# A change to a kernel

A Trainium2 kernel in Tile for eight cores. Each change is traced through the code before it is run; then its result is given, and at the end why.

## The inputs

From the reference program:

~~~python
kernel_name = 'mk_decoder_preln_d1_seqx_r8_6a9439'
~~~

The reference program's inputs, by name, type and shape, before any split over the cores:

~~~text
x: bfloat16 [4, 256, 128]
ctx_1024: bfloat16 [4, 64, 128]
L0_attn_w_qkv: bfloat16 [128, 384]
L0_attn_ln_w: bfloat16 [128]
L0_attn_w_proj: bfloat16 [128, 128]
L0_xattn_ln_gamma: bfloat16 [128]
L0_xattn_ln_beta: bfloat16 [128]
L0_xattn_w_q: bfloat16 [128, 1024]
L0_xattn_w_kv: bfloat16 [128, 2048]
L0_xattn_w_out: bfloat16 [1024, 128]
L0_xattn_b_out: bfloat16 [128]
L0_xattn_gate: bfloat16 [1]
L0_ffn_router_w: bfloat16 [16, 128]
L0_ffn_bias: bfloat16 [16]
L0_ffn_gate_w: bfloat16 [16, 128, 128]
L0_ffn_up_w: bfloat16 [16, 128, 128]
L0_ffn_down_w: bfloat16 [16, 128, 128]
L0_ffn_sh_gate_w: bfloat16 [128, 256]
L0_ffn_sh_up_w: bfloat16 [128, 256]
L0_ffn_sh_down_w: bfloat16 [256, 128]
~~~

## The kernel

This version passes the check below.

~~~python
import ml_dtypes
import numpy as np
import concourse.bass as bass
import concourse.tile as tile
from concourse import mybir
DP = ("core_a", "core_b", "hbm")
F32 = mybir.dt.float32
F32R = mybir.dt.float32r
F16 = mybir.dt.float16
BF = mybir.dt.bfloat16
I32 = mybir.dt.int32
ALU = mybir.AluOpType
ACT = mybir.ActivationFunctionType
AX = mybir.AxisListType
def input_shard_spec():
    return {
        "x": (("core_a", "core_b"), "hbm", None),
        "ctx_1024": (("core_a", "core_b"), None, None),
    }
def _consts():
    p = np.arange(128)
    mask_t = np.where((p[:, None] % 32) > np.arange(32)[None, :], -1e30, 0.0)
    mask_s = np.where(np.arange(32)[None, :] > (p[:, None] % 32), -1e30, 0.0)
    ones_bd = (p[:, None] // 32 == (np.arange(128)[None, :] // 8) % 4).astype(np.float64)
    blk2 = (p[:, None] // 64 == np.arange(2)[None, :]).astype(np.float64)
    c = np.concatenate([mask_t, mask_s, ones_bd, blk2], axis=1)
    return np.ascontiguousarray(c.astype(ml_dtypes.bfloat16))
def kernel(tc: tile.TileContext, ins: dict, outs: list) -> None:
    nc = tc.nc
    sp = nc.sync
    P = 128
    cst = nc.inline_tensor(_consts(), name="kconsts")
    low = nc.inline_tensor(
        np.ascontiguousarray(np.broadcast_to(np.r_[-2.0 - np.arange(16) * 2.0**-19, 3e38], (128, 17)).astype(np.float32)), name="klow"
    )
    with tc.sbuf_pool(name="sb", bufs=1) as sb, tc.psum_pool(name="ps", bufs=1) as ps:
        def st(shape, dt, name):
            return sb.tile(list(shape), dt, name=name)
        def bank(i, shape, dt, name):
            return ps.tile(list(shape), dt, name=name, tag="b%d" % i)
        mine = st([P, 128], BF, "mine")
        every = st([P, 8, 128], BF, "every")
        ET = mybir.EngineType
        with tc.manual_schedule(engines={ET.PE, ET.DVE, ET.Activation, ET.Pool, ET.SP}):
            _body(tc, nc, ins, st, bank, cst, low, mine)
        with tc.collective(replica_groups=[list(range(8))], shared_outs=[every[:]], sems=1) as cc:
            (recv,) = cc.sems
            cc.remote_dma_broadcast_einops(every[:], mine[:], remote_sem=recv, repeat="R (q i) f -> S (R q) i f", sizes={"i": 8})
            cc.wait_inc(recv, 16, acquire=[every[:]])
        sp.dma_start(out=outs[0][:, :, :].flatten_outer_dims().rearrange("(p i) f -> p i f", i=8), in_=every[:])
def _body(tc, nc, ins, st, bank, cst, low, mine):
    P = 128
    pe, act, dve, pool, sp = nc.tensor, nc.scalar, nc.vector, nc.gpsimd, nc.sync
    x_sb = st([P, 128], BF, "x_sb")
    wqkv = st([P, 384], BF, "wqkv")
    ctx = st([64, 128], BF, "ctx")
    cs_t = st([P, 194], BF, "cs_t")
    lnw = st([P, 128], BF, "lnw")
    wkv = st([P, 2048], BF, "wkv")
    wq2 = st([P, 1024], BF, "wq2")
    wp = st([P, 128], BF, "wp")
    wo2 = st([P, 8, 128], BF, "wo2")
    gb = st([P, 2], BF, "gb")
    gate = st([P, 1], BF, "gate")
    bo = st([1, 128], BF, "bo")
    rw = st([16, 128], BF, "rw")
    rbias = st([P, 16], BF, "rbias")
    masked = st([P, 17], F32, "masked")
    gw = st([P, 18, 128], BF, "gw")
    uw = st([P, 18, 128], BF, "uw")
    dw = st([P, 18, 128], BF, "dw")
    sp.dma_start(out=x_sb[:], in_=ins["x"][:, :, :].flatten_outer_dims())
    act.dma_start(out=wqkv[:], in_=ins["L0_attn_w_qkv"][:, :])
    sp.dma_start(out=ctx[:], in_=ins["ctx_1024"][:, :, :].flatten_outer_dims())
    act.dma_start(out=lnw[:], in_=ins["L0_attn_ln_w"][:].unsqueeze(0).broadcast_to([P, 128]))
    sp.dma_start(out=cs_t[:], in_=cst[:, :])
    sp.dma_start(out=wkv[:], in_=ins["L0_xattn_w_kv"][:, :])
    sp.dma_start(out=wq2[:], in_=ins["L0_xattn_w_q"][:, :])
    sp.dma_start(out=wp[:], in_=ins["L0_attn_w_proj"][:, :])
    sp.dma_start(out=wo2[:], in_=ins["L0_xattn_w_out"][:, :].rearrange("(j p) n -> p j n", p=128))
    sp.dma_start(out=gw[:, 16:18, :], in_=ins["L0_ffn_sh_gate_w"][:, :].rearrange("d (s f) -> d s f", s=2))
    sp.dma_start(out=uw[:, 16:18, :], in_=ins["L0_ffn_sh_up_w"][:, :].rearrange("d (s f) -> d s f", s=2))
    sp.dma_start(out=gw[:, 0:16, :], in_=ins["L0_ffn_gate_w"][:, :, :].rearrange("e d f -> d e f"))
    sp.dma_start(out=uw[:, 0:16, :], in_=ins["L0_ffn_up_w"][:, :, :].rearrange("e d f -> d e f"))
    sp.dma_start(out=dw[:, 16:18, :], in_=ins["L0_ffn_sh_down_w"][:, :].rearrange("(s f) d -> f s d", s=2))
    sp.dma_start(out=dw[:, 0:16, :], in_=ins["L0_ffn_down_w"][:, :, :].rearrange("e f d -> f e d"))
    ident_t = st([P, 128], BF, "ident")
    id16_t = st([P, 128], F16, "id16")
    onesf = st([P, 128], BF, "onesf")
    kh = st([P, 4, 136], F16, "kh")
    kl = st([P, 4, 136], F16, "kl")
    vh = st([P, 128], F16, "vh")
    vl = st([P, 128], F16, "vl")
    sel = st([P, 4, 4, 32], F16, "sel")
    qh = st([P, 4, 160], F16, "qh")
    ql = st([P, 4, 160], F16, "ql")
    dve.memset(onesf[:], 1.0)
    pool.affine_select(
        out=ident_t[:], in_=onesf[:], pattern=[[-1, 128]], compare_op=ALU.is_equal, fill=0.0, base=0, channel_multiplier=1
    )
    pool.tensor_copy(id16_t[:], ident_t[:])
    ident, id16, ones = ident_t[:], id16_t[:], onesf[:]
    c5 = st([P, 4], F32, "c5")
    dve.memset(c5[:, 1:2], 1e-10)
    dve.memset(c5[:, 2:3], -0.5)
    for t in (kh, qh, kl, ql):
        dve.memset(t[:].rearrange("p a x -> p (a x)").bitcast(F32), 0.0)
    dve.tensor_copy(sel[:], id16_t[:].rearrange("p (g k) -> p g k", k=32).unsqueeze(2).broadcast_to([P, 4, 4, 32]))
    pool.dma_start(out=gb[:, 0:1], in_=ins["L0_xattn_ln_gamma"][:].unsqueeze(1))
    pool.dma_start(out=gb[:, 1:2], in_=ins["L0_xattn_ln_beta"][:].unsqueeze(1))
    pool.dma_start(out=gate[:], in_=ins["L0_xattn_gate"][:].unsqueeze(0).broadcast_to([P, 1]))
    w2 = st([P, 128], F32, "w2")
    pool.tensor_tensor(out=w2[:], in0=lnw[:], in1=lnw[:], op=ALU.mult)
    pool.dma_start(out=bo[:], in_=ins["L0_xattn_b_out"][:].unsqueeze(0))
    pool.dma_start(out=rw[:], in_=ins["L0_ffn_router_w"][:, :])
    pool.dma_start(out=rbias[:], in_=ins["L0_ffn_bias"][:].unsqueeze(0).broadcast_to([P, 16]))
    pool.dma_start(out=masked[:], in_=low[:, :])
    mask_t = cs_t[:, 0:32]
    mask_s = cs_t[:, 32:64]
    ones_bd = cs_t[:, 64:192]
    blk2 = cs_t[:, 192:194]
    act.preload_act_table_set("natural_log_exp_and_others")
    def kview(t):
        return t[:, :, 0:128].rearrange("p a (r e) -> p a r e", e=32)[:, :, :, 0:8]
    def qview(t):
        return t[:, :, 0:32]
    def kflat(t, a):
        return t[:].rearrange("p a x -> p (a x)")[:, a * 128:(a + 1) * 128]
    x1t = bank(5, [P, 128], F32, "x1")
    x1 = x1t[:]
    fill_rhs = ones.unsqueeze(1).broadcast_to([P, 2, 128])
    wcount = [0]
    def warm(n, b, m=128):
        t = bank(b, [P, 256], F32, "warm%d" % wcount[0])
        wcount[0] += 1
        for k in range(n):
            pe.matmul(t[0:m, :], ones[:, 0:m], fill_rhs, start=True, stop=True)
    warm(8, 7)
    xT_ps = bank(0, [P, 128], BF, "xT_ps")
    pe.transpose(xT_ps[:], x_sb[:], ident)
    xT = st([P, 128], BF, "xT")
    dve.tensor_copy(xT[:], xT_ps[:])
    warm(1, 7)
    cs_ps = bank(2, [P, 384], F32, "cs_ps")
    csb = st([P, 384], F32, "csb")
    qkv = bank(1, [P, 384], F32, "qkv")
    sl = [slice(128, 256), slice(0, 128), slice(256, 384)]
    for i in range(2):
        pe.matmul(cs_ps[:, sl[i]], ones, wqkv[:, sl[i]], start=True, stop=True)
    for i in range(3):
        pe.matmul(qkv[:, sl[i]], xT[:], wqkv[:, sl[i]], start=True, stop=True)
    cs2_ps = bank(4, [P, 128], F32, "cs2_ps")
    pe.matmul(cs2_ps[:], ones, wqkv[:, sl[2]], start=True, stop=True)
    act.copy(csb[:, sl[0]], cs_ps[:, sl[0]])
    act.copy(csb[:, sl[1]], cs_ps[:, sl[1]])
    act.copy(csb[:, sl[2]], cs2_ps[:])
    pe.matmul(x1, ident, x_sb[:], start=True, stop=False, skip_group_check=True)
    cT_ps = bank(6, [P, 64], BF, "cT_ps")
    pe.transpose(cT_ps[:], ctx[:], ident[0:64, 0:64])
    cT = st([P, 64], BF, "cT")
    ST = bank(3, [P, 512], F32, "ST")
    pe.matmul(ST[:], ident, mask_t.unsqueeze(1).broadcast_to([P, 16, 32]), start=True, stop=False)
    warm(4, 7)
    stt = st([P, 6], F32, "stt")
    mv = st([P, 2], F32, "mv")
    nmu = st([P, 1], F32, "nmu")
    epsp = st([P, 1], F32, "epsp")
    qk = st([P, 2, 128], F32, "qk")
    ss = st([P, 3], F32, "ss")
    junk = st([P, 2, 128], F32, "junk")
    dve.bn_stats(stt[:], x_sb[:])
    dve.bn_aggr(mv[:], stt[:])
    dve.tensor_scalar(out=nmu[:], in0=mv[:, 0:1], scalar1=-1.0, scalar2=None, op0=ALU.mult)
    dve.tensor_scalar(out=epsp[:], in0=mv[:, 1:2], scalar1=1e-5, scalar2=1e-6, op0=ALU.add, op1=ALU.mult)
    dve.tensor_scalar(out=ss[:, 2:3], in0=mv[:, 1:2], scalar1=1e-5, scalar2=128.0 * (1.0 - 1e-6), op0=ALU.add, op1=ALU.mult)
    dve.scalar_tensor_tensor(out=qk[:, 1, :], in0=csb[:, 128:256], scalar=nmu[:], in1=qkv[:, 128:256], op0=ALU.mult, op1=ALU.add)
    act.activation(out=junk[:, 1, :], in_=qk[:, 1, :], func=ACT.Square, accum_out=ss[:, 1:2])
    dve.scalar_tensor_tensor(out=qk[:, 0, :], in0=csb[:, 0:128], scalar=nmu[:], in1=qkv[:, 0:128], op0=ALU.mult, op1=ALU.add)
    dve.scalar_tensor_tensor(
        out=junk[:, 0, :], in0=qk[:, 0, :], scalar=1.0, in1=qk[:, 0, :], op0=ALU.mult, op1=ALU.mult, accum_out=ss[:, 0:1]
    )
    lns = st([P, 3], F32, "lns")
    rqk = st([P, 3], F32, "rqk")
    act.activation(out=lns[:], in_=ss[:], func=ACT.Ln, bias=epsp[:], scale=1.0 / 128)
    act.activation(out=rqk[:], in_=lns[:], func=ACT.Exp, scale=-0.5)
    kw = st([P, 128], F32, "kw")
    vc = st([P, 128], F32, "vc")
    dve.scalar_tensor_tensor(out=kw[:], in0=qk[:, 1, :], scalar=float(8.0**-0.5), in1=w2[:], op0=ALU.mult, op1=ALU.mult)
    dve.scalar_tensor_tensor(out=vc[:], in0=csb[:, 256:384], scalar=nmu[:], in1=qkv[:, 256:384], op0=ALU.mult, op1=ALU.add)
    kr = "p (r a d) -> p a r d"
    qr = "p (r e) -> p r e"
    kw_v = kw[:].rearrange(kr, r=4, a=4)
    q_v = qk[:, 0, :].rearrange(qr, r=4)
    dve.tensor_scalar(out=kview(kh), in0=kw_v, scalar1=rqk[:, 1:2], scalar2=None, op0=ALU.mult)
    act.activation(out=qview(qh), in_=q_v, func=ACT.Copy, scale=rqk[:, 0:1])
    kn = st([P, 128], F32, "kn")
    qn = st([P, 128], F32, "qn")
    act.activation(out=qn[:], in_=qk[:, 0, :], func=ACT.Copy, scale=rqk[:, 0:1])
    dve.tensor_scalar(out=kn[:], in0=kw[:], scalar1=rqk[:, 1:2], scalar2=None, op0=ALU.mult)
    dve.tensor_tensor(out=kview(kl), in0=kn[:].rearrange(kr, r=4, a=4), in1=kview(kh), op=ALU.subtract)
    pool.tensor_tensor(out=qview(ql), in0=qn[:].rearrange(qr, r=4), in1=qview(qh), op=ALU.subtract)
    act.activation(out=vh[:], in_=vc[:], func=ACT.Copy, scale=rqk[:, 2:3])
    def gv(t):
        return t[:].rearrange("p g (a k) -> p a g k", k=32)
    def pv(t, o):
        return t[:, o:o + 4, :].rearrange("p a (g k) -> p a g k", k=32)
    S = bank(1, [P, 512], F32, "S")
    thk_ps = bank(0, [P, 4, 128], F16, "thk_ps")
    thq_ps = bank(4, [P, 4, 128], F16, "thq_ps")
    tlk_ps = bank(2, [P, 4, 128], F16, "tlk_ps")
    kTh = st([P, 4, 128], F16, "kTh")
    qTh_t = st([P, 4, 128], F16, "qTh")
    qTh = [qTh_t[:, g, :] for g in range(4)]
    kTl = st([P, 4, 128], F16, "kTl")
    qTl = st([P, 4, 128], F16, "qTl")
    pe.matmul(S[:], ident, mask_s.unsqueeze(1).broadcast_to([P, 16, 32]), start=True, stop=False)
    warm(3, 7)
    for t, src in ((thk_ps, kh), (thq_ps, qh), (tlk_ps, kl)):
        for a in range(4):
            pe.transpose(t[:, a, :], kflat(src, a), id16)
    dve.tensor_copy(cT[:], cT_ps[:])
    tlq_ps = bank(6, [P, 4, 128], F16, "tlq_ps")
    for a in range(4):
        pe.transpose(tlq_ps[:, a, :], kflat(ql, a), id16)
    dve.tensor_copy(gv(kTh), pv(thk_ps, 0))
    dve.tensor_copy(gv(qTh_t), pv(thq_ps, 0))
    dve.scalar_tensor_tensor(out=vl[:], in0=vc[:], scalar=rqk[:, 2:3], in1=vh[:], op0=ALU.mult, op1=ALU.subtract)
    act.copy(gv(kTl), pv(tlk_ps, 0))
    act.copy(gv(qTl), pv(tlq_ps, 0))
    k2_ps = bank(0, [P, 8, 64], F32, "k2_ps")
    for j in range(8):
        pe.matmul(k2_ps[:, j, :], wkv[:, 128 * j:128 * j + 128], cT[:], start=True, stop=True)
    for g in range(4):
        pe.matmul(S[:, 128 * g:128 * g + 128], qTh[g], kTh[:, g, :], start=False, stop=(g == 3))
    for g in range(4):
        pe.matmul(ST[:, 128 * g:128 * g + 128], kTh[:, g, :], qTh[g], start=False, stop=False)
    vbh = st([P, 4, 128], F16, "vbh")
    vbl = st([P, 4, 128], F16, "vbl")
    def vb_mm(src, dst):
        for g in range(4):
            pe.matmul(dst[:, g, :], sel[:, g, :, :].rearrange("p a k -> p (a k)"), src[:], start=True, stop=True)
    vbh_ps = bank(7, [P, 4, 128], F32, "vbh_ps")
    vb_mm(vh, vbh_ps)
    for g in range(4):
        pe.matmul(ST[:, 128 * g:128 * g + 128], kTl[:, g, :], qTh[g], start=False, stop=False)
    for kt, qt in ((kTh, qTl),):
        for g in range(4):
            pe.matmul(ST[:, 128 * g:128 * g + 128], kt[:, g, :], qt[:, g, :], start=False, stop=False)
    tg = st([P, 2], F32, "tg")
    bt = st([1, 128], F32R, "bt")
    one1 = st([1, 128], F32R, "one1")
    pool.tensor_copy(one1[:], onesf[0:1, :])
    nm = st([P, 16], BF, "nm")
    dve.tensor_reduce(nm[:], S[:].rearrange("p (g k) -> p g k", k=32), axis=AX.X, op=ALU.max, negate=True)
    k2 = st([P, 8, 64], F16, "k2")
    v2 = st([P, 8, 64], F16, "v2")
    act.activation(out=tg[:, 0:1], in_=gate[:], func=ACT.Exp, scale=2.0)
    act.activation(out=k2[:], in_=k2_ps[:], func=ACT.Copy, scale=0.125)
    for g in range(4):
        for a in range(4):
            i = 4 * g + a
            pe.matmul(
                ST[32 * a:32 * a + 32, 128 * g:128 * g + 128],
                nm[:, i:i + 1].broadcast_to([P, 32]),
                ident,
                start=False,
                stop=(g == 3),
            )
    vbl_ps = bank(2, [P, 4, 128], F32, "vbl_ps")
    vb_mm(vl, vbl_ps)
    v2_ps = bank(6, [P, 8, 64], F32, "v2_ps")
    for j in range(8):
        pe.matmul(v2_ps[:, j, :], wkv[:, 1024 + 128 * j:1024 + 128 * j + 128], cT[:], start=True, stop=True)
    PT = st([P, 4, 128], F16, "PT")
    act.activation(out=PT[:].rearrange("p g c -> p (g c)"), in_=ST[:], func=ACT.Exp)
    wqT_ps = bank(1, [P, 4, 128], BF, "wqT_ps")
    wqT2_ps = bank(3, [P, 4, 128], BF, "wqT2_ps")
    for j in range(4):
        pe.transpose(wqT_ps[:, j, :], wq2[:, 128 * j:128 * j + 128], ident)
    wqT = st([P, 8, 128], BF, "wqT")
    dve.tensor_tensor(out=vbh[:], in0=vbh_ps[:], in1=ones_bd.unsqueeze(1).broadcast_to([P, 4, 128]), op=ALU.mult)
    dve.tensor_tensor(out=vbl[:], in0=vbl_ps[:], in1=ones_bd.unsqueeze(1).broadcast_to([P, 4, 128]), op=ALU.mult)
    dve.tensor_scalar(out=tg[:, 0:1], in0=tg[:, 0:1], scalar1=1.0, scalar2=None, op0=ALU.add)
    dve.tensor_copy(wqT[:, 0:4, :], wqT_ps[:])
    dve.reciprocal(tg[:, 1:2], tg[:, 0:1])
    dve.tensor_scalar(out=tg[:, 0:1], in0=tg[:, 1:2], scalar1=-2.0, scalar2=1.0, op0=ALU.mult, op1=ALU.add)
    L_ps = bank(0, [P, 128], F32, "L_ps")
    for r in range(4):
        pe.matmul(
            L_ps[32 * r:32 * r + 32, :], ones_bd[:, 32 * r:32 * r + 32], PT[:, :, 32 * r:32 * r + 32], start=True, stop=True
        )
    rL = st([P, 128], F32, "rL")
    lnL = st([P, 128], F32, "lnL")
    act.activation(out=lnL[:], in_=L_ps[:], func=ACT.Ln)
    act.activation(out=rL[:], in_=lnL[:], func=ACT.Exp, scale=-1.0)
    act.copy(v2[:], v2_ps[:])
    yT = bank(4, [P, 128], F32, "yT")
    for g in range(4):
        for vb, first in ((vbh, True), (vbl, False)):
            for r in range(4):
                o = yT[32 * r:32 * r + 32, 32 * g:32 * g + 32]
                pe.matmul(o, vb[:, g, 32 * r:32 * r + 32], PT[:, g, 32 * r:32 * r + 32], start=first, stop=not first)
    for j in range(4):
        pe.transpose(wqT2_ps[:, j, :], wq2[:, 512 + 128 * j:640 + 128 * j], ident)
    wpr = st([P, 128], F32R, "wpr")
    pool.tensor_copy(wpr[:], wp[:])
    gbf = st([P, 2], F32, "gbf")
    pool.tensor_copy(gbf[:], gb[:])
    gs = st([P, 8], F32, "gs")
    pool.memset(gs[:, 4:8], -3e38)
    th1 = st([P, 17], F32, "th1")
    pool.memset(th1[:, 16:17], 2e-20)
    bias2 = st([P, 4, 2, 4], F32, "bias2")
    bias2v = bias2[:].rearrange("p g d e -> p g (d e)")
    for d in range(2):
        pool.tensor_scalar(
            out=bias2[:, :, d, :], in0=rbias[:].rearrange("p (g e) -> p g e", e=4), scalar1=2.0, scalar2=1.0, op0=ALU.mult, op1=ALU.add
        )
    yn = st([P, 128], F32R, "yn")
    dve.tensor_tensor(out=yn[:], in0=yT[:], in1=rL[:], op=ALU.mult)
    dve.tensor_copy(wqT[:, 4:8, :], wqT2_ps[:])
    dve.tensor_scalar(out=bt[:], in0=bo[:], scalar1=tg[0:1, 0:1], scalar2=None, op0=ALU.mult)
    G = st([P, 2, 512], F16, "G")
    U = st([P, 2, 4, 128], F16, "U")
    gps = [bank(2, [P, 8, 64], F32, "gp0"), bank(0, [P, 8, 64], F32, "gp1")]
    for j in range(4):
        for par in range(2):
            pe.matmul(
                gps[par][:, j, :], wqT[64 * par:64 * par + 64, j, :], k2[64 * par:64 * par + 64, j, :], start=True, stop=True
            )
    pe.matmul(x1, yn[:], wpr[:], start=False, stop=True, skip_group_check=True)
    for j in range(4, 8):
        for par in range(2):
            pe.matmul(
                gps[par][:, j, :], wqT[64 * par:64 * par + 64, j, :], k2[64 * par:64 * par + 64, j, :], start=True, stop=True
            )
    def layer_stats(src, tag):
        s6 = st([P, 6], F32, "s6" + tag)
        m2 = st([P, 2], F32, "m2" + tag)
        dve.bn_stats(s6[:], src)
        dve.bn_aggr(m2[:], s6[:])
        return m2
    ups = [bank(6, [P, 4, 128], F32, "up0"), bank(7, [P, 4, 128], F32, "up1")]
    for par in range(2):
        for j in range(8):
            h2 = j % 2
            pe.matmul(
                ups[par][64 * h2:64 * h2 + 64, j // 2, :],
                v2[64 * par:64 * par + 64, j, :],
                wo2[64 * par:64 * par + 64, j, :],
                start=True,
                stop=True,
            )
    rwT_ps = bank(3, [P, 16], BF, "rwT_ps")
    pe.transpose(rwT_ps[:], rw[:], ident[0:16, 0:16])
    warm(6, 4)
    mv2 = layer_stats(x1, "b")
    ln2 = st([P, 1], F32, "ln2")
    rstd2 = st([P, 1], F32, "rstd2")
    act.activation(out=ln2[:], in_=mv2[:, 1:2], func=ACT.Ln, bias=c5[:, 1:2], scale=1.0 + 1e-5)
    act.activation(out=rstd2[:], in_=ln2[:], func=ACT.Exp, scale=-0.5)
    rwT = st([P, 16], BF, "rwT")
    act.activation(out=rwT[:], in_=rwT_ps[:], func=ACT.Copy, scale=0.5)
    act.copy(G[:, 0, :], gps[0][:].rearrange("p j k -> p (j k)"))
    act.copy(G[:, 1, :], gps[1][:].rearrange("p j k -> p (j k)"))
    act.activation(out=U[:, 0, :, :], in_=ups[0][:], func=ACT.Copy, scale=tg[:, 0:1])
    act.activation(out=U[:, 1, :, :], in_=ups[1][:], func=ACT.Copy, scale=tg[:, 0:1])
    xn2 = st([P, 128], F16, "xn2")
    dve.tensor_scalar(out=xn2[:], in0=x1, scalar1=mv2[:, 0:1], scalar2=rstd2[:], op0=ALU.subtract, op1=ALU.mult)
    xn2_ps = bank(3, [P, 128], F16, "xn2_ps")
    pe.transpose(xn2_ps[:], xn2[:], id16)
    xnT = st([P, 128], F16, "xnT")
    warm(3, 4)
    dve.tensor_scalar(out=xnT[:], in0=xn2_ps[:], scalar1=gbf[:, 0:1], scalar2=gbf[:, 1:2], op0=ALU.mult, op1=ALU.add)
    S2 = [bank(1, [P, 512], F32, "S2a"), bank(4, [P, 512], F32, "S2b")]
    ST2 = [bank(2, [P, 4, 128], F32, "ST2a"), bank(0, [P, 4, 128], F32, "ST2b")]
    for par in range(2):
        pe.matmul(S2[par][:], xnT[:], G[:, par, :], start=True, stop=True)
    for par in range(2):
        for jj in range(4):
            pe.matmul(ST2[par][:, jj, :], G[:, par, 128 * jj:128 * jj + 128], xnT[:], start=(jj == 0), stop=False)
    rs_ps = bank(3, [P, 16], F32, "rs_ps")
    pe.matmul(rs_ps[:], ones, rwT[:], start=True, stop=True)
    nrs = st([P, 16], F32, "nrs")
    act.activation(out=nrs[:], in_=rs_ps[:], func=ACT.Copy, scale=-1.0)
    nm2 = st([P, 2, 8], BF, "nm2")
    PT2 = st([P, 2, 4, 128], F16, "PT2")
    rl = st([P, 16], F16, "rl")
    PN = st([P, 2, 4, 128], F16, "PN")
    l_ps = [None, None]
    rlB = [None, None]
    for par in range(2):
        dve.tensor_reduce(nm2[:, par, :], S2[par][:].rearrange("p (h k) -> p h k", k=64), axis=AX.X, op=ALU.max, negate=True)
        for j in range(8):
            h2 = j % 2
            pe.matmul(
                ST2[par][64 * h2:64 * h2 + 64, j // 2, :],
                nm2[:, par, j:j + 1].broadcast_to([P, 64]),
                ident,
                start=False,
                stop=(j >= 6),
            )
        act.activation(out=PT2[:, par, :, :], in_=ST2[par][:], func=ACT.Exp)
        if par == 0:
            warm(2, 7, 64)
    act.preload_act_table_set("silu_and_others")
    def denominators_mm(par):
        l_ps[par] = bank(3 if par == 0 else 1, [P, 8], F32, "l_ps%d" % par)
        for jj in range(4):
            pe.matmul(l_ps[par][:, 2 * jj:2 * jj + 2], PT2[:, par, jj, :], blk2, start=True, stop=True)
    def recip(par):
        with nc.allow_low_precision(reason="fp16 softmax denominators"):
            dve.reciprocal(rl[:, 8 * par:8 * par + 8], l_ps[par][:])
    def spread(par):
        rlB[par] = bank(6 if par == 0 else 4, [P, 4, 128], F16, "rlB%d" % par)
        for j in range(8):
            h2 = j % 2
            pe.transpose(
                rlB[par][64 * h2:64 * h2 + 64, j // 2, :], rl[:, 8 * par + j:8 * par + j + 1].broadcast_to([P, 64]), id16
            )
    pe.matmul(x1, one1[:], bt[:], start=False, stop=False, skip_group_check=True)
    denominators_mm(0)
    recip(0)
    x1T_t = bank(2, [P, 128], F32, "x1T")
    x1T = x1T_t[:]
    pe.matmul(x1T, x_sb[:], ident, start=True, stop=False)
    pe.matmul(x1T, wpr[:], yn[:], start=False, stop=False)
    pe.matmul(x1T, bt[:], one1[:], start=False, stop=False)
    denominators_mm(1)
    recip(1)
    spread(0)
    warm(1, 7, 64)
    spread(1)
    warm(2, 7, 64)
    dve.tensor_tensor(out=PN[:, 0, :, :], in0=rlB[0][:], in1=PT2[:, 0, :, :], op=ALU.mult)
    dve.tensor_tensor(out=PN[:, 1, :, :], in0=rlB[1][:], in1=PT2[:, 1, :, :], op=ALU.mult)
    def u_mm(par, lo, hi):
        for jj in range(lo, hi):
            pe.matmul(x1, PN[:, par, jj, :], U[:, par, jj, :], start=False, stop=(par == 1 and jj == 3), skip_group_check=True)
    def uT_mm(par, lo, hi):
        for jj in range(lo, hi):
            pe.matmul(x1T, U[:, par, jj, :], PN[:, par, jj, :], start=False, stop=(par == 1 and jj == 3))
    u_mm(0, 0, 4)
    uT_mm(0, 0, 1)
    u_mm(1, 0, 4)
    uT_mm(0, 1, 4)
    uT_mm(1, 0, 4)
    s63 = st([P, 6], F32, "s6c")
    mv3 = st([P, 2], F32, "m2c")
    xh = st([P, 128], BF, "xh")
    xl = st([P, 128], BF, "xl")
    dve.bn_stats(s63[:], x1)
    act.copy(xh[:], x1T)
    dve.bn_aggr(mv3[:], s63[:])
    rstd3 = st([P, 1], F32, "rstd3")
    v3 = st([P, 1], F32, "v3")
    dve.tensor_scalar(out=v3[:], in0=mv3[:, 1:2], scalar1=1e-5, scalar2=None, op0=ALU.add)
    pool.tensor_tensor(out=rstd3[:], in0=v3[:], in1=c5[:, 2:3], op=ALU.pow)
    dve.tensor_tensor(out=xl[:], in0=x1T, in1=xh[:], op=ALU.subtract)
    warm(4, 7)
    lg = bank(4, [P, 16], F32, "lg")
    pe.matmul(lg[:], xh[:], rwT[:], start=True, stop=False)
    pe.matmul(lg[:], xl[:], rwT[:], start=False, stop=True)
    lgc = st([P, 16], F32, "lgc")
    dve.scalar_tensor_tensor(out=lgc[:], in0=nrs[:], scalar=mv3[:, 0:1], in1=lg[:], op0=ALU.mult, op1=ALU.add)
    th = st([P, 16], F32, "th")
    act.activation(out=th[:], in_=lgc[:], func=ACT.Tanh, scale=rstd3[:])
    hh = st([P, 128], BF, "hh")
    dve.tensor_scalar(out=hh[:], in0=x1, scalar1=mv3[:, 0:1], scalar2=rstd3[:], op0=ALU.subtract, op1=ALU.mult)
    warm(4, 7)
    hT_ps = bank(4, [P, 128], BF, "hT_ps")
    pe.transpose(hT_ps[:], hh[:], ident)
    hT = st([P, 128], BF, "hT")
    act.copy(hT[:], hT_ps[:])
    grp = [(16, 2), (0, 4), (4, 4), (8, 4), (12, 4)]
    GB = [3, 1, 2, 0, 2]
    UB = [3, 6, 7, 1, 3]
    gp_t, up_t, sg_t, a1_t, us_t, a2_t = [{} for _ in range(6)]
    def gateup(i):
        gate_mm(i)
        up_mm(i)
    def gate_mm(i):
        e0, n = grp[i]
        if i == 0:
            both = bank(3, [P, 4, 128], F32, "gups0")
            gp_t[0], up_t[0] = both[:, 0:2, :], both[:, 2:4, :]
        else:
            gp_t[i] = bank(GB[i], [P, n, 128], F32, "gps%d" % i)
        for k in range(n):
            pe.matmul(gp_t[i][:, k, :], gw[:, e0 + k, :], hT[:], start=True, stop=True)
    def up_mm(i):
        e0, n = grp[i]
        if i > 0:
            up_t[i] = bank(UB[i], [P, n, 128], F32, "ups%d" % i)
        for k in range(n):
            pe.matmul(up_t[i][:, k, :], uw[:, e0 + k, :], hT[:], start=True, stop=True)
    def silu(i):
        sg_t[i] = st([P, grp[i][1], 128], BF, "sg%d" % i)
        act.activation(out=sg_t[i][:], in_=gp_t[i][:], func=ACT.Silu)
    def up_copy(i):
        us_t[i] = st([P, grp[i][1], 128], BF, "us%d" % i)
        act.copy(us_t[i][:], up_t[i][:])
    def a1(i, eng):
        a1_t[i] = st([P, grp[i][1], 128], BF, "a1%d" % i)
        eng.tensor_tensor(out=a1_t[i][:], in0=us_t[i][:] if i in us_t else up_t[i][:], in1=sg_t[i][:], op=ALU.mult)
    gateup(0)
    silu(0)
    s2 = st([P, 4, 2, 4], F32, "s2")
    thv = th[:].rearrange("p (g e) -> p g e", e=4)
    dve.tensor_tensor(out=s2[:], in0=thv.unsqueeze(2).broadcast_to([P, 4, 2, 4]), in1=bias2[:], op=ALU.add)
    s2f = s2[:].rearrange("p g d e -> p g (d e)")
    pr = st([P, 4, 6], F32, "pr")
    dve.tensor_tensor(out=pr[:, :, 0:4], in0=s2f[:, :, 0:4], in1=s2f[:, :, 1:5], op=ALU.add)
    dve.tensor_tensor(out=pr[:, :, 4:6], in0=s2f[:, :, 0:2], in1=s2f[:, :, 2:4], op=ALU.add)
    dve.tensor_scalar(out=th1[:, 0:16], in0=th[:], scalar1=1.0, scalar2=None, op0=ALU.add)
    dve.tensor_reduce(gs[:, 0:4], pr[:], axis=AX.X, op=ALU.max)
    gateup(1)
    silu(1)
    gateup(2)
    silu(2)
    up_copy(2)
    a1(2, pool)
    t8 = st([P, 8], F32, "t8")
    dve.max(t8[:], gs[:])
    gm = st([P, 4], I32, "gm")
    dve.tensor_scalar(out=gm[:], in0=gs[:, 0:4], scalar1=t8[:, 1:2], scalar2=None, op0=ALU.is_ge)
    dve.copy_predicated(
        masked[:, 0:16].rearrange("p (g e) -> p g e", e=4), gm[:].unsqueeze(2).broadcast_to([P, 4, 4]), s2f[:, :, 0:4]
    )
    e8 = st([P, 8], F32, "e8")
    dve.max(e8[:], masked[:, 0:16])
    a1(0, dve)
    tw = st([P, 17], BF, "tw")
    tws = st([P, 1], F32, "tws")
    dve.scalar_tensor_tensor(out=tw[:], in0=masked[:], scalar=e8[:, 3:4], in1=th1[:], op0=ALU.is_ge, op1=ALU.mult, accum_out=tws[:])
    cB = [bank(4, [P, 8, 128], BF, "cBa"), None]
    def spread_cw(h):
        for e in range(8):
            pe.transpose(cB[h][:, e, :], tw[:, 8 * h + e:8 * h + e + 1].broadcast_to([P, 128]), ident)
    def down(i, src, acc, first, last):
        e0, n = grp[i]
        for k in range(n):
            pe.matmul(acc, src[:, k, :], dw[:, e0 + k, :], start=first and k == 0, stop=last and k == n - 1, skip_group_check=True)
    gate_mm(3)
    silu(3)
    spread_cw(0)
    up_mm(3)
    a1(1, dve)
    gate_mm(4)
    silu(4)
    down(0, a1_t[0], x1, False, True)
    x2s = st([P, 128], F32, "x2s")
    cB[1] = bank(6, [P, 8, 128], BF, "cBb")
    up_mm(4)
    up_copy(4)
    spread_cw(1)
    act.copy(x2s[:], x1)
    routed = bank(7, [P, 128], F32, "routed")
    def a2(i):
        a2_t[i] = st([P, 4, 128], BF, "a2%d" % i)
        o = 4 * ((i - 1) % 2)
        dve.tensor_tensor(out=a2_t[i][:], in0=cB[(i - 1) // 2][:, o:o + 4, :], in1=a1_t[i][:], op=ALU.mult)
    rtw = st([P, 1], F32, "rtw")
    dve.reciprocal(rtw[:], tws[:])
    dve.tensor_scalar(out=rtw[:], in0=rtw[:], scalar1=2.5, scalar2=None, op0=ALU.mult)
    a2(1)
    a1(3, dve)
    down(1, a2_t[1], routed[:], True, False)
    a2(2)
    down(2, a2_t[2], routed[:], False, False)
    a2(3)
    down(3, a2_t[3], routed[:], False, False)
    a1(4, dve)
    a2(4)
    down(4, a2_t[4], routed[:], False, True)
    dve.scalar_tensor_tensor(out=mine[:], in0=routed[:], scalar=rtw[:], in1=x2s[:], op0=ALU.mult, op1=ALU.add)
~~~

## The check

Each version is built for the chip and then run in the instruction-level simulator with its race detector on. The run must end, and the outputs must be finite and agree with the reference within bounds. A version can fail by a data race, a semaphore race, a deadlock, NaN or inf, wrong values, a read of memory that it has not written, or a refusal by the build. The simulator fills memory that was never written with NaN and refuses most reads of bytes that still belong to an earlier tile. Tile gives a tile its slot at its first write; tiles of one tag take their slots in the order in which the code first writes them, while other ready work may be reordered; a deadlock over slots is found when the kernel is built.

## Change 1, to the kernel above

~~~diff
--- before.py
+++ after.py
@@ -306,6 +306,12 @@
     pool.tensor_copy(wpr[:], wp[:])
     gbf = st([P, 2], F32, "gbf")
     pool.tensor_copy(gbf[:], gb[:])
+    beta = st([P, 1], F16, "beta")
+    pool.tensor_copy(beta[:], gb[:, 1:2])
+    idr = st([P, 128], F32R, "idr")
+    idn = st([P, 128], F32R, "idn")
+    pool.tensor_copy(idr[:], ident)
+    pool.tensor_scalar(out=idn[:], in0=ident, scalar1=-1.0, scalar2=None, op0=ALU.mult)
     gs = st([P, 8], F32, "gs")
     pool.memset(gs[:, 4:8], -3e38)
     th1 = st([P, 17], F32, "th1")
@@ -322,18 +328,29 @@
     dve.tensor_scalar(out=bt[:], in0=bo[:], scalar1=tg[0:1, 0:1], scalar2=None, op0=ALU.mult)
     G = st([P, 2, 512], F16, "G")
     U = st([P, 2, 4, 128], F16, "U")
-    gps = [bank(2, [P, 8, 64], F32, "gp0"), bank(0, [P, 8, 64], F32, "gp1")]
-    for j in range(4):
-        for par in range(2):
-            pe.matmul(
-                gps[par][:, j, :], wqT[64 * par:64 * par + 64, j, :], k2[64 * par:64 * par + 64, j, :], start=True, stop=True
-            )
+    gps = [bank(2, [P, 2, 4, 64], F32, "gp0"), bank(0, [P, 2, 4, 64], F32, "gp1")]
+    def g_mm(hf):
+        for j in range(4 * hf, 4 * hf + 4):
+            for par in range(2):
+                pe.matmul(
+                    gps[hf][:, par, j - 4 * hf, :],
+                    wqT[64 * par:64 * par + 64, j, :],
+                    k2[64 * par:64 * par + 64, j, :],
+                    start=True,
+                    stop=True,
+                )
+    def g_dst(hf):
+        return G[:, :, 256 * hf:256 * hf + 256]
+    def g_src(hf):
+        return gps[hf][:].rearrange("p r j k -> p r (j k)")
+    g_mm(0)
+    act.copy(g_dst(0), g_src(0))
     pe.matmul(x1, yn[:], wpr[:], start=False, stop=True, skip_group_check=True)
-    for j in range(4, 8):
-        for par in range(2):
-            pe.matmul(
-                gps[par][:, j, :], wqT[64 * par:64 * par + 64, j, :], k2[64 * par:64 * par + 64, j, :], start=True, stop=True
-            )
+    x1T_t = bank(3, [P, 128], F32, "x1T")
+    x1T = x1T_t[:]
+    pe.matmul(x1T, x_sb[:], ident, start=True, stop=False, skip_group_check=True)
+    pe.matmul(x1T, wpr[:], yn[:], start=False, stop=True, skip_group_check=True)
+    g_mm(1)
     def layer_stats(src, tag):
         s6 = st([P, 6], F32, "s6" + tag)
         m2 = st([P, 2], F32, "m2" + tag)
@@ -351,38 +368,48 @@
                 start=True,
                 stop=True,
             )
-    rwT_ps = bank(3, [P, 16], BF, "rwT_ps")
+    rwT_ps = bank(1, [P, 16], BF, "rwT_ps")
     pe.transpose(rwT_ps[:], rw[:], ident[0:16, 0:16])
-    warm(6, 4)
-    mv2 = layer_stats(x1, "b")
-    ln2 = st([P, 1], F32, "ln2")
-    rstd2 = st([P, 1], F32, "rstd2")
-    act.activation(out=ln2[:], in_=mv2[:, 1:2], func=ACT.Ln, bias=c5[:, 1:2], scale=1.0 + 1e-5)
-    act.activation(out=rstd2[:], in_=ln2[:], func=ACT.Exp, scale=-0.5)
     rwT = st([P, 16], BF, "rwT")
     act.activation(out=rwT[:], in_=rwT_ps[:], func=ACT.Copy, scale=0.5)
-    act.copy(G[:, 0, :], gps[0][:].rearrange("p j k -> p (j k)"))
-    act.copy(G[:, 1, :], gps[1][:].rearrange("p j k -> p (j k)"))
+    rs_ps = bank(1, [P, 16], F32, "rs_ps")
+    pe.matmul(rs_ps[:], ones, rwT[:], start=True, stop=True)
+    mv2 = layer_stats(x1, "b")
+    mu2 = st([P, 1], F32R, "mu2")
+    dve.tensor_copy(mu2[:], mv2[:, 0:1])
+    dve.tensor_copy(g_dst(1), g_src(1))
+    ln2 = st([P, 1], F32, "ln2")
+    rstd2 = st([P, 1], F32R, "rstd2")
+    act.activation(out=ln2[:], in_=mv2[:, 1:2], func=ACT.Ln, bias=c5[:, 1:2], scale=1.0 + 1e-5)
+    nrs = st([P, 16], F32, "nrs")
+    act.activation(out=nrs[:], in_=rs_ps[:], func=ACT.Copy, scale=-1.0)
+    act.activation(out=rstd2[:], in_=ln2[:], func=ACT.Exp, scale=-0.5)
+    warm(1, 4)
+    pe.matmul(x1T, mu2[:].broadcast_to([P, 128]), idn[:], start=False, stop=True, skip_group_check=True)
+    warm(2, 4)
+    xg = st([P, 128], F32, "xg")
+    act.activation(out=xg[:], in_=x1T, func=ACT.Copy, scale=gbf[:, 0:1])
+    rB2 = bank(4, [P, 128], F32, "rB2")
+    pe.matmul(rB2[:], rstd2[:].broadcast_to([P, 128]), idr[:], start=True, stop=True)
+    xnT = st([P, 128], F16, "xnT")
+    dve.tensor_tensor(out=xnT[:], in0=rB2[:], in1=xg[:], op=ALU.mult)
     act.activation(out=U[:, 0, :, :], in_=ups[0][:], func=ACT.Copy, scale=tg[:, 0:1])
     act.activation(out=U[:, 1, :, :], in_=ups[1][:], func=ACT.Copy, scale=tg[:, 0:1])
-    xn2 = st([P, 128], F16, "xn2")
-    dve.tensor_scalar(out=xn2[:], in0=x1, scalar1=mv2[:, 0:1], scalar2=rstd2[:], op0=ALU.subtract, op1=ALU.mult)
-    xn2_ps = bank(3, [P, 128], F16, "xn2_ps")
-    pe.transpose(xn2_ps[:], xn2[:], id16)
-    xnT = st([P, 128], F16, "xnT")
-    warm(3, 4)
-    dve.tensor_scalar(out=xnT[:], in0=xn2_ps[:], scalar1=gbf[:, 0:1], scalar2=gbf[:, 1:2], op0=ALU.mult, op1=ALU.add)
-    S2 = [bank(1, [P, 512], F32, "S2a"), bank(4, [P, 512], F32, "S2b")]
+    S2 = [bank(1, [P, 512], F32, "S2a"), None]
     ST2 = [bank(2, [P, 4, 128], F32, "ST2a"), bank(0, [P, 4, 128], F32, "ST2b")]
-    for par in range(2):
-        pe.matmul(S2[par][:], xnT[:], G[:, par, :], start=True, stop=True)
-    for par in range(2):
+    def st2_mm(par, rhs, first):
         for jj in range(4):
-            pe.matmul(ST2[par][:, jj, :], G[:, par, 128 * jj:128 * jj + 128], xnT[:], start=(jj == 0), stop=False)
-    rs_ps = bank(3, [P, 16], F32, "rs_ps")
-    pe.matmul(rs_ps[:], ones, rwT[:], start=True, stop=True)
-    nrs = st([P, 16], F32, "nrs")
-    act.activation(out=nrs[:], in_=rs_ps[:], func=ACT.Copy, scale=-1.0)
+            pe.matmul(ST2[par][:, jj, :], G[:, par, 128 * jj:128 * jj + 128], rhs, start=first and jj == 0, stop=False)
+    beta_b = beta[:].broadcast_to([P, 128])
+    pe.matmul(S2[0][:], beta_b, G[:, 0, :], start=True, stop=False)
+    st2_mm(0, beta_b, True)
+    pe.matmul(S2[0][:], xnT[:], G[:, 0, :], start=False, stop=True)
+    S2[1] = bank(4, [P, 512], F32, "S2b")
+    pe.matmul(S2[1][:], xnT[:], G[:, 1, :], start=True, stop=False)
+    pe.matmul(S2[1][:], beta_b, G[:, 1, :], start=False, stop=True)
+    st2_mm(0, xnT[:], False)
+    st2_mm(1, xnT[:], True)
+    st2_mm(1, beta_b, False)
     nm2 = st([P, 2, 8], BF, "nm2")
     PT2 = st([P, 2, 4, 128], F16, "PT2")
     rl = st([P, 16], F16, "rl")
@@ -405,7 +432,7 @@
             warm(2, 7, 64)
     act.preload_act_table_set("silu_and_others")
     def denominators_mm(par):
-        l_ps[par] = bank(3 if par == 0 else 1, [P, 8], F32, "l_ps%d" % par)
+        l_ps[par] = bank(2 if par == 0 else 1, [P, 8], F32, "l_ps%d" % par)
         for jj in range(4):
             pe.matmul(l_ps[par][:, 2 * jj:2 * jj + 2], PT2[:, par, jj, :], blk2, start=True, stop=True)
     def recip(par):
@@ -421,11 +448,7 @@
     pe.matmul(x1, one1[:], bt[:], start=False, stop=False, skip_group_check=True)
     denominators_mm(0)
     recip(0)
-    x1T_t = bank(2, [P, 128], F32, "x1T")
-    x1T = x1T_t[:]
-    pe.matmul(x1T, x_sb[:], ident, start=True, stop=False)
-    pe.matmul(x1T, wpr[:], yn[:], start=False, stop=False)
-    pe.matmul(x1T, bt[:], one1[:], start=False, stop=False)
+    pe.matmul(x1T, bt[:], one1[:], start=False, stop=False, skip_group_check=True)
     denominators_mm(1)
     recip(1)
     spread(0)
@@ -439,7 +462,7 @@
             pe.matmul(x1, PN[:, par, jj, :], U[:, par, jj, :], start=False, stop=(par == 1 and jj == 3), skip_group_check=True)
     def uT_mm(par, lo, hi):
         for jj in range(lo, hi):
-            pe.matmul(x1T, U[:, par, jj, :], PN[:, par, jj, :], start=False, stop=(par == 1 and jj == 3))
+            pe.matmul(x1T, U[:, par, jj, :], PN[:, par, jj, :], start=False, stop=(par == 1 and jj == 3), skip_group_check=True)
     u_mm(0, 0, 4)
     uT_mm(0, 0, 1)
     u_mm(1, 0, 4)
@@ -452,26 +475,32 @@
     dve.bn_stats(s63[:], x1)
     act.copy(xh[:], x1T)
     dve.bn_aggr(mv3[:], s63[:])
-    rstd3 = st([P, 1], F32, "rstd3")
+    rstd3 = st([P, 1], F32R, "rstd3")
     v3 = st([P, 1], F32, "v3")
     dve.tensor_scalar(out=v3[:], in0=mv3[:, 1:2], scalar1=1e-5, scalar2=None, op0=ALU.add)
     pool.tensor_tensor(out=rstd3[:], in0=v3[:], in1=c5[:, 2:3], op=ALU.pow)
+    dmu = st([P, 1], F32, "dmu")
+    dmur = st([P, 1], F32R, "dmur")
+    dve.tensor_tensor(out=dmu[:], in0=mv3[:, 0:1], in1=mu2[:].bitcast(F32), op=ALU.subtract)
+    dve.tensor_copy(dmur[:], dmu[:])
     dve.tensor_tensor(out=xl[:], in0=x1T, in1=xh[:], op=ALU.subtract)
-    warm(4, 7)
+    warm(3, 7)
     lg = bank(4, [P, 16], F32, "lg")
     pe.matmul(lg[:], xh[:], rwT[:], start=True, stop=False)
     pe.matmul(lg[:], xl[:], rwT[:], start=False, stop=True)
+    pe.matmul(x1T, dmur[:].broadcast_to([P, 128]), idn[:], start=False, stop=True, skip_group_check=True)
+    xc = st([P, 128], F32, "xc")
+    act.copy(xc[:], x1T)
+    rB3 = bank(0, [P, 128], F32, "rB3")
+    warm(1, 7)
+    pe.matmul(rB3[:], rstd3[:].broadcast_to([P, 128]), idr[:], start=True, stop=True)
     lgc = st([P, 16], F32, "lgc")
-    dve.scalar_tensor_tensor(out=lgc[:], in0=nrs[:], scalar=mv3[:, 0:1], in1=lg[:], op0=ALU.mult, op1=ALU.add)
+    dve.scalar_tensor_tensor(out=lgc[:], in0=nrs[:], scalar=dmu[:], in1=lg[:], op0=ALU.mult, op1=ALU.add)
     th = st([P, 16], F32, "th")
-    act.activation(out=th[:], in_=lgc[:], func=ACT.Tanh, scale=rstd3[:])
-    hh = st([P, 128], BF, "hh")
-    dve.tensor_scalar(out=hh[:], in0=x1, scalar1=mv3[:, 0:1], scalar2=rstd3[:], op0=ALU.subtract, op1=ALU.mult)
-    warm(4, 7)
-    hT_ps = bank(4, [P, 128], BF, "hT_ps")
-    pe.transpose(hT_ps[:], hh[:], ident)
+    act.activation(out=th[:], in_=lgc[:], func=ACT.Tanh, scale=rstd3[:].bitcast(F32))
+    warm(3, 7)
     hT = st([P, 128], BF, "hT")
-    act.copy(hT[:], hT_ps[:])
+    dve.tensor_tensor(out=hT[:], in0=rB3[:], in1=xc[:], op=ALU.mult)
     grp = [(16, 2), (0, 4), (4, 4), (8, 4), (12, 4)]
     GB = [3, 1, 2, 0, 2]
     UB = [3, 6, 7, 1, 3]
~~~

### Trace

1. Hunks in order.
 - a) New SBUF tiles `beta` (F16 [128,1]), `idr` and `idn` (F32R [128,128]), all written by Pool.
 - b) `gps` becomes two [128,2,4,64] F32 tiles in banks 2 and 0, now indexed by j half instead of by `par`. G's first half is copied early by ACT. `x1T` moves to bank 3 and starts here.
 - c) `rwT_ps` and `rs_ps` move to bank 1. `mu2` and `rstd2` are F32R. `xn2` and its transpose go; `xg`, `rB2` (bank 4) and a new `xnT` replace them. S2 and ST2 are accumulated from `xnT` and `beta_b`.
 - d) `l_ps0` moves from bank 3 to bank 2, and the old `x1T` start is removed.
 - e) `uT_mm` gains `skip_group_check`.
 - f) `rstd3` becomes F32R. `dmu`, `dmur`, `xc` and `rB3` (bank 0) are new. `hh` and `hT_ps` go, and `hT` is a DVE product.

2. Hunk a. `ident` comes from Pool's `affine_select`, `gb` from two DMAs on Pool's queue, and Tile orders both against the new readers. `idn` = -1 on the diagonal, exact in any format. All operands are SBUF, which Pool may use. About 1 KiB per partition is added, so space is no concern. This hunk is sound.

3. Is the algebra of the new LN right? `pe.matmul(x1T, mu2[:].broadcast_to([P, 128]), idn[:], ...)` gives out[m,t] = sum over k of mu2[k]·idn[k,t] = -mu2[t] for every feature m, and x1T is [feature, token]. `xg` then scales by gamma per partition, which is the feature. `rB2[m,t]` = rstd2[t]. So `xnT` is the normalised input without beta. Beta's part is S2 += beta_b^T·G and ST2 += G^T·beta_b, which restores it for all tokens. The algebra holds.

4. Does the third LN stay consistent? x1T already has the stored mu2 taken off, so `lg` = rw·(x1 - mu2). `nrs` is -rs, and `dmu` = mean3 - mu2 is read from the same stored F32R bits, so `lgc` = rw·(x1 - mean3). `xc` takes off `dmur`, and `hT` = rB3[t]·xc. `act.copy(xh...)` and the `xl` subtraction both read x1T before `dmur`'s matmul writes it; Tile makes that matmul wait. The F32R rounding of rstd3 is one positive factor per token and does not reorder the logits.

5. Slots, bank by bank, for a tile that is overwritten before its last reader.
 - Bank 3: ST, `wqT2_ps` (read by the DVE copy into `wqT[:, 4:8, :]`, emitted earlier), `x1T` (last reader `xc`), `gups0`, `ups4` later.
 - Bank 1: `wqT_ps`, `rwT_ps`, `rs_ps` (reader `nrs`), `S2a`, `l_ps1`, `gps1`.
 - Bank 2: `vbl_ps`, `gp0` (reader `act.copy(g_dst(0), g_src(0))`), `ST2a`, `l_ps0`, `gps2`.
 - Bank 0: `L_ps`, `gp1`, `ST2b`, `rB3`, `gps3`.
 - Bank 4: `yT`, two warm tiles, `rB2` (reader `xnT`), `S2b`, `rlB1`, `lg`, `cBa`.
 In each, the last reader is emitted before the next first write, and no engine's program order closes a cycle. In particular `S2[1] = bank(4, ...)` is created after `xnT`'s DVE line, and PE's earlier work does not feed from S2b. No deadlock over slots.

6. Are the accumulations kept? x1T starts with `start=True`; all later writes there use `start=False` and nothing else lives in bank 3 until `gups0`, so its bits stay set. `st2_mm(0, beta_b, True)` starts only at jj = 0: the bits of the bank are cleared there, so jj = 1, 2, 3 overwrite and the `xnT` pass then adds. For par 1 the order is `xnT`, then `beta_b`. Both sums come out complete, and the `nm2` matmuls add afterwards as before.

7. Hunk b by hand. `g_mm(0)`: j = 0, par = 0 takes `wqT[0:64, 0, :]` and `k2[0:64, 0, :]`, with K = 64 on array rows 0-63, and writes `gps[0][:, 0, 0, :]`: bank 2, bytes 0-255, all four quadrants. The next instruction, par = 1, takes partitions 64:128, that is rows 64-127, and writes `gps[0][:, 1, 0, :]`: bank 2, bytes 1024-1279, all four quadrants. The middle trip j = 2 writes bytes 512-767 and 1536-1791, and j = 3 ends the same way. `g_mm(1)` does this in bank 0 for j = 4 to 7.

8. Does anything order the par = 0 matmul against the par = 1 matmul? They sit in different row tiles of the array. The Trainium skill's TensorE page says matmuls in distinct row groups run concurrently, starting about 4 ns apart; each streams 64 columns, so they overlap. Their bytes are disjoint, and both come from PE, so only queue order stands between them. The PSUM page states that different row tiles may not access one bank at the same time, that software must synchronise them, and that two such writes into one bank × quadrant raise the collision, with wrong sums possible. Tile gives two TensorE instructions queue order only, and that does not cover row tiles.

9. Did the earlier version have this? There `gps[par]` gave par 0 bank 2 and par 1 bank 0, so each row tile had its own bank. The unchanged `ups[par]` loop does likewise: within one bank only the column half `h2` varies, which is a column tile and allowed. The regrouping by `hf` removes that separation. In the new pair loop there is no instruction between the two writes, since the `act.copy` comes after all eight.

10. Other row-tile pairs. `rwT_ps` (K = 16) and `rs_ps` (K = 128) are separate tiles, with ACT's read between them. `bt`/`one1` (K = 1) into x1T uses the first row group, which the full-height matmuls there also occupy, so they cannot run side by side. Only `g_mm` pairs disjoint rows in one bank.

11. Remaining legality: `dve.tensor_tensor` for `xnT` and `hT` takes one PSUM and one SBUF input; `xg` and `xc` are ACT reads of PSUM; F32R pairs match on both sides of each new matmul. A stationary operand with step 0 in F32R is new here; the Trainium skill does not say it is refused.

12. Weighing. The values, slots and accumulation groups hold on paper. The one certain fault is met in `g_mm(0)` at j = 0: two unordered TensorE writes from row tiles 0 and 64 into bank 2, repeated in bank 0. The forecast is a race report on that PSUM bank conflict. The remaining doubt is whether the simulator models row tiles in this way.

Verdict before the run: it fails with a data race (chance of passing: 20 in 100).

### Result

The version failed with a data race.

~~~text
concourse.bass_interp.WorkerRaceCondition: Worker process crashed during simulation: 1 (exit code 1), 2 (exit code 1), 3 (exit code 1), 4 (exit code 1), 5 (exit code 1), 6 (exit code 1), 7 (exit code 1), 8 (exit code 1)
Worker 1 raised bass_rust.PsumBankConflict: PSUM bank conflict (core 0): PE WRITE(gp0_434) and the earlier PE WRITE(gp0_434) both use PSUM bank 3, partitions 0-31, and nothing orders them: the earlier instruction is PE instruction #288 and engine PE is only synchronized with PE instructions through #206. PSUM collision: two Tensor Engine matmuls from different row tiles (stationary operands at SBUF partitions 0 and 64, tiling mode 64x128) write the same PSUM bank quadrant (partitions 0-127 and 0-127) without ordering. The PE array runs different row tiles of one tiling mode concurrently; on tr [cut]
Prior Instruction I-436 :  PE Matmult out=[dt.float32@gp0_434_set:[[512, 128], [1, 64]]] in=[dt.float16@k2_315_set:[[512, 64], [1, 64]], dt.bfloat16@wqT_357_set:[[1024, 64], [1, 128]]] start_tensor_calc=True stop_tensor_calc=True tile_size=(64, 128) tile_position=(0, 0) ldweights=False  layer=timed_kernel
Current Instruction I-437 :  PE Matmult out=[dt.float32@gp0_434_set+256:[[512, 128], [1, 64]]] in=[dt.float16@k2_315_set+32768:[[512, 64], [1, 64]], dt.bfloat16@wqT_357_set+65536:[[1024, 64], [1, 128]]] start_tensor_calc=True stop_tensor_calc=True tile_size=(64, 128) tile_position=(64, 0) ldweights=False  layer=timed_kernel
Prior Instruction Traceback:
File "kernel.py", line 45, in kernel
_body(tc, nc, ins, st, bank, cst, low, mine)
File "kernel.py", line 346, in _body
g_mm(0)
File "kernel.py", line 335, in g_mm
pe.matmul(
~~~

## Trying a fix

Steps 7 to 9 found this fault. I-436 and I-437 are the par 0 and par 1 matmuls of j = 0 in `g_mm(0)`, row tiles 0 and 64, both in `gp0_434`, at offsets 0 and 256. Physical bank 3 is the slot of tag b2. Each `par` needs its own bank, with the halves kept inside it.

~~~diff
--- before.py
+++ after.py
@@ -334,5 +334,5 @@
             for par in range(2):
                 pe.matmul(
-                    gps[hf][:, par, j - 4 * hf, :],
+                    gps[par][:, hf, j - 4 * hf, :],
                     wqT[64 * par:64 * par + 64, j, :],
                     k2[64 * par:64 * par + 64, j, :],
@@ -340,10 +340,11 @@
                     stop=True,
                 )
-    def g_dst(hf):
-        return G[:, :, 256 * hf:256 * hf + 256]
-    def g_src(hf):
-        return gps[hf][:].rearrange("p r j k -> p r (j k)")
+    def g_dst(hf, par):
+        return G[:, par, 256 * hf:256 * hf + 256]
+    def g_src(hf, par):
+        return gps[par][:, hf, :, :].rearrange("p j k -> p (j k)")
     g_mm(0)
-    act.copy(g_dst(0), g_src(0))
+    for par in range(2):
+        act.copy(g_dst(0, par), g_src(0, par))
     pe.matmul(x1, yn[:], wpr[:], start=False, stop=True, skip_group_check=True)
     x1T_t = bank(3, [P, 128], F32, "x1T")
@@ -378,5 +379,6 @@
     mu2 = st([P, 1], F32R, "mu2")
     dve.tensor_copy(mu2[:], mv2[:, 0:1])
-    dve.tensor_copy(g_dst(1), g_src(1))
+    for par in range(2):
+        dve.tensor_copy(g_dst(1, par), g_src(1, par))
     ln2 = st([P, 1], F32, "ln2")
     rstd2 = st([P, 1], F32R, "rstd2")
~~~

Row tile 0 now writes only `gp0` and row tile 64 only `gp1`, as in the passing kernel. `g_mm(1)` shares both banks with the early ACT copies, so Tile makes PE wait for them; those copies need only `g_mm(0)`, so no cycle arises. Slots and space are unchanged, and all copies precede `ST2`. What remains is that the first run stopped early: the F32R broadcasts, bit casts and the new accumulation of `x1T` are still untested. Chance of passing: 80 in 100.

The patched version passed the check.

The run confirms the per-`par` banks and, in the simulator only, as nothing ran on a chip, the rest of change 1. The patch cures the fault. It gives up an overlap: `g_mm(1)` now shares both banks with the early ACT copies and waits for them, where the change wrote bank 0 beside the copy from bank 2. "Row tile 0 now writes only `gp0` and row tile 64 only `gp1`" holds among the `gps` tiles; in the `ups` loop row tile 0 also writes `ups[0]` and row tile 64 `ups[1]`, again in separate banks. No other place needs mending.

## Why change 1 failed

The PSUM page of the Trainium skill decides: different row tiles may not access one bank at the same time, and software must order them. Disjoint columns do not help, and queue order between TensorE instructions does not cover row tiles. Before the change, `gps[par]` kept them in separate banks. The fault is real on a chip too: that page measures error 1004 at four or more fp32 columns per matmul, and these have 64.

The trace in hindsight. The forecast was right, and by the true cause. Steps 7 to 9 decided it, and their byte ranges hold when recounted. Step 4 leaves out the factor 0.5 that `rwT` carries; `lg` and `nrs` both hold it, so its argument stands.

Step 12's doubt whether the simulator models row tiles is settled: it does. The patched version keeps the F32R step-0 stationary operands, the LN algebra, the slot order and the accumulation order, so steps 3 to 6 and 11 are borne out, in the simulator only. The exception is step 5's reader of `gp0`: one early copy there, two in the patched version, of which one reads `gp1`, and each tile has a DVE reader as well. Step 11's remark on the F32R operand argued partly from the absence of a refusal; the run now supports it. Step 10's search for other pairs met no contradiction.

To carry over. When a PSUM tile is regrouped, list for each bank which SBUF partition ranges the matmuls writing it start from; two matmuls from different row tiles of one tiling mode, here at partitions 0 and 64, that write the same quadrants with only queue order between them need separate banks, or a real wait or an explicit drain between them, even for disjoint columns.
